# A change to a kernel

A Trainium2 kernel in raw Bass. Each change is traced through the code before it is run; then its result is given, and at the end why.

## The inputs

From the reference program:

~~~python
kernel_name = 'mk_gnn_preln_d4_gnn_r8_113cc4'
~~~

The reference program's inputs, by name, type and shape:

~~~text
x: float32 [12500, 64]
src: int32 [400000]
dst: int32 [400000]
edge_weight: float32 [400000]
L0_gnn_W1: float32 [128, 64]
L0_gnn_b1: float32 [64]
L0_gnn_W2: float32 [64, 64]
L0_gnn_b2: float32 [64]
L1_gnn_W: float32 [64, 64]
L1_gnn_b: float32 [64]
L2_gnn_W1: float32 [128, 64]
L2_gnn_b1: float32 [64]
L2_gnn_W2: float32 [128, 64]
L2_gnn_b2: float32 [64]
L3_gnn_W_self: float32 [64, 64]
L3_gnn_b_self: float32 [64]
L3_gnn_W_neigh: float32 [64, 64]
L3_gnn_b_neigh: float32 [64]
~~~

## The kernel

This version passes the check below. Parts that the changes do not touch are left out, as marked.

~~~python
import concourse.bass as bass
from concourse import mybir
from contextlib import ExitStack
N, E, D = 12500, 400000, 64
P = 128
TILES = -(-N // P)
ROWS = P * TILES
LANE = E // P
K = 25
R = 5
BLOCKS = LANE // K
ITERS = BLOCKS // R
# ... lines 13 to 31 left out
NT = 7
NGROUPS = TILES // NT
SG = 512
GMAX = 880
UG = 4
UNITS = GMAX // UG
# ... lines 38 to 41 left out
BEYOND = 2.0 * E
def build(nc, x, src, dst, edge_weight, l0_w1, l0_b1, l0_w2, l0_b2, l1_w, l1_b,
          l2_w1, l2_b1, l2_w2, l2_b2, l3_ws, l3_bs, l3_wn, l3_bn, out):
    f32, bf16, i32, u8 = mybir.dt.float32, mybir.dt.bfloat16, mybir.dt.int32, mybir.dt.uint8
# ... lines 46 to 48 left out
    assert (E + TILES * (SG - 1)) // SG <= GMAX and UNITS % 4 == 0 and GMAX * SG * RW == P * 440 * ZERO_COLS
    ctx = ExitStack()
    with ctx:
        def sb(name, shape, dt=f32):
            return ctx.enter_context(nc.sbuf_tensor(name, shape, dt))
# ... lines 54 to 56 left out
        def sem(name):
            if name not in sems:
                sems[name] = ctx.enter_context(nc.semaphore(name))
            return sems[name]
        def dram(name, shape, dt=f32):
            return nc.dram_tensor(name, shape, dt).ap()
        tab_edge_a = dram("tab_edge_a", (ROWS, D))
        tab_edge_b = dram("tab_edge_b", (ROWS, D))
        x_pad = dram("x_pad", (ROWS, D))
        counts = [dram(f"counts{h}", (BLOCKS, P, RH, P), u8) for h in range(2)]
        agg = dram("agg", (ROWS, D))
        k_lin, r_lin = dram("k_lin", (E,)), dram("r_lin", (E,))
        kr = dram("kr", (NCHUNK + 1, 2 * CH))
        keep_lin, mark_lin = dram("keep_lin", (P * P,)), dram("mark_lin", (P * P,))
        chunk_lin = dram("chunk_lin", (P, P), i32)
        tab_last = dram("tab_last", (ROWS, D))
        edge_rows = dram("edge_rows", (E, D))
# ... lines 74 to 80 stand in the diff
        X = sb("X", [P, TILES, D])
        HM = sb("HM", [P, 2, TILES, D])
        H, M = HM[:, 0, :, :], HM[:, 1, :, :]
        dst_f = sb("dst_f", [P, LANE])
        keep = sb("keep", [P, LANE])
        RF = sb("RF", [P, 2 * R * K * D])
        half = R * K * D
        ring = RF[:, 0:half].rearrange("p (r k f) -> p r k f", r=R, k=K)
        fill = RF[:, half:2 * half].rearrange("p (r k f) -> p r k f", r=R, k=K)
        idx = sb("idx", [P, R, K], i32)
        idx2 = sb("idx2", [P, R, K], i32)
        rblk, qblk = sb("rblk", [P, R, K]), sb("qblk", [P, R, K])
        wblk = sb("wblk", [P, R, K])
        mblk = sb("mblk", [P, 2, K])
        rtwice = sb("rtwice", [P, K, 2], bf16)
        inrank, atbase = sb("inrank", [P, K]), sb("atbase", [P, K])
# ... lines 97 to 102 stand in the diff
        eqw = sb("eqw", [P, 2, 4, P])
        hq, hr, ht = (sb(n, [P, PIVOTS]) for n in ("hq", "hr", "ht"))
        hi = sb("hi", [P, PIVOTS], i32)
        pivot = sb("pivot", [P, PIVOTS])
        ident = sb("ident", [P, P])
        before = sb("before", [P, P])
        earlier = sb("earlier", [P, P])
        iota_i = sb("iota_i", [P, P], i32)
        iota_b = sb("iota_b", [P, P], bf16)
        colp_i = sb("colp_i", [P, 2], i32)
        lane0 = sb("lane0", [P, 1])
        spare = sb("spare", [P, 1])
        ones = sb("ones", [P, P])
        two_eye = sb("two_eye", [P, D])
        row128_i = sb("row128_i", [P, 1], i32)
# ... lines 118 to 122 left out
        cix = sb("cix", [P, R], i32)
        node128T = sb("node128T", [P, BLOCKS])
        lastT = sb("lastT", [P, BLOCKS], i32)
# ... lines 126 to 132 left out
        node_i = sb("node_i", [P, TILES + 1], i32)
        chunk_f = sb("chunk_f", [P, TILES + 1])
        chunk_i = sb("chunk_i", [P, TILES + 1], i32)
# ... lines 136 to 142 left out
        start_i = sb("start_i", [P, TILES], i32)
        end_i = sb("end_i", [P, TILES], i32)
        fix_i = sb("fix_i", [P, 1], i32)
        first_i = sb("first_i", [P, 1], i32)
        prev_i = sb("prev_i", [P, 1], i32)
# ... lines 148 to 154 left out
        zero_row = sb("zero_row", [P, D])
        lane_init = sb("lane_init", [P, D])
        bad = sb("bad", [P, 2])
        bad_i = sb("bad_i", [1, 1], i32)
        c_dst, c_src = sb("c_dst", [P, 1], i32), sb("c_src", [P, 1], i32)
        c_w, c_dst_f, c_next, c_rank, c_after, c_new, c_step = (
            sb(n, [P, 1]) for n in ("c_w", "c_dst_f", "c_next", "c_rank", "c_after", "c_new", "c_step"))
        c_pos, c_home = sb("c_pos", [P, 1], i32), sb("c_home", [P, 1], i32)
# ... lines 163 to 169 left out
        base, iota_p = kp[:, 0:TILES], kp[:, P:2 * P]
# ... lines 171 to 179 left out
        m_words = M.rearrange("p t f -> p (t f)")
# ... lines 181 to 212 left out
        same = hT[:, 0, :].bitcast(bf16)[:, 0:K * K].rearrange("p (a b) -> p a b", b=K)
# ... lines 214 to 216 left out
        keepg = flat(crow[:, :, :])[:, 0:GMAX]
        UC = UG * SUB_ROWS
# ... lines 219 to 222 left out
        running = [RF[:, run_at + k * UG * D:run_at + (k + 1) * UG * D].rearrange("p (g f) -> p g f", f=D)
# ... lines 224 to 240 left out
        def wait(e, name, n):
            if not (isinstance(n, int) and n <= 0):
                e.wait_ge(sem(name), n)
# ... lines 244 to 260 left out
        def bcast(ap2, n=D):
            return ap2.unsqueeze(2).broadcast_to([P, ap2.shape[1], n])
        def brow3(b, n):
            return b.unsqueeze(1).broadcast_to([P, n, D])
        SUB = [range(a, min(a + 4, NT)) for a in range(0, NT, 4)]
        assert len(SUB) % 2 == 0 and TILES == NT * NGROUPS
        MM = {n: k * NGROUPS * len(SUB) for k, n in enumerate(("ab", "gcn", "hop1", "hop2", "last"))}
        def batches(name, g):
            return [(MM[name] + g * len(SUB) + q, q % 2, [g * NT + t for t in ts]) for q, ts in enumerate(SUB)]
        def mm_tables(name):
            return {"ab": [(H, w_ab[:, :])], "gcn": [(M, w_gcn[:, :])],
                    "hop1": [(H, w_hop1[:, 0, :]), (M, w_hop1[:, 1, :])],
                    "hop2": [(H, w_hop2[:, 0, :]), (M, w_hop2[:, 1, :])],
                    "last": [(H, w_last[:, 0, :]), (M, w_last[:, 1, :])]}[name]
# ... lines 275 to 309 left out
        def norm_vector(e, chain, g):
            ts = slice(g * NT, (g + 1) * NT)
            xs, h, m = X[:, ts, :], H[:, ts, :], M[:, ts, :]
            mean, var = stat["mean"][:, ts], stat["var"][:, ts]
            chain(e.tensor_reduce(out=mean, in_=xs, op=ALU.add, axis=AX.X))
            chain(e.tensor_scalar(mean, mean, 1.0 / D, None, ALU.mult))
            chain(e.tensor_tensor(h, xs, bcast(mean), ALU.subtract))
            chain(e.tensor_tensor(m, h, h, ALU.mult))
            e.tensor_reduce(out=var, in_=m, op=ALU.add, axis=AX.X).then_inc(sem("var"), 1)
        def norm_rest(e, chain, l, g):
            ts = slice(g * NT, (g + 1) * NT)
# ... lines 321 to 323 left out
            chain(e.scalar_tensor_tensor(out=h, in0=h, scalar=0.0, in1=bcast(rstd), op0=ALU.max, op1=ALU.mult))
        def norm_scalar(e, l, g):
            ts = slice(g * NT, (g + 1) * NT)
# ... lines 327 to 329 left out
        def divide_steps(e, val, n, q=None, r=None, t=None, ti=None):
            if q is None:
                q, r, t, ti = hq[:, 0:n], hr[:, 0:n], ht[:, 0:n], hi[:, 0:n]
            yield e.tensor_scalar(ti, val, 1.0 / TILES, None, ALU.mult)
            yield e.tensor_copy(q, ti)
            yield e.scalar_tensor_tensor(out=r, in0=q, scalar=-float(TILES), in1=val, op0=ALU.mult, op1=ALU.add)
            yield e.tensor_scalar(t, r, 0.0, None, ALU.is_lt)
            yield e.tensor_tensor(q, q, t, ALU.subtract)
            yield e.scalar_tensor_tensor(out=r, in0=t, scalar=float(TILES), in1=r, op0=ALU.mult, op1=ALU.add)
            yield e.tensor_scalar(t, r, float(TILES), None, ALU.is_ge)
            yield e.tensor_tensor(q, q, t, ALU.add)
            yield e.scalar_tensor_tensor(out=r, in0=t, scalar=-float(TILES), in1=r, op0=ALU.mult, op1=ALU.add)
# ... lines 342 to 344 left out
        def onehot_steps(e, name, base, groups):
            for g in groups:
                k = g % HBUF
                wait(e, name + "_used", base + g - HBUF + 1)
                for c in range(HG):
                    j = g * HG + c
                    yield e.tensor_scalar(oh_q[:, k, c, :], iota_b[:, :], hq[:, j:j + 1], None, ALU.is_equal)
                    last = e.tensor_scalar(oh_r[:, k, c, :], iota_b[:, 0:TILES], hr[:, j:j + 1], None, ALU.is_equal)
# ... lines 353 to 355 left out
        def onehots(e, name, base, groups):
            for _ in onehot_steps(e, name, base, groups):
                pass
        def count_tensor(e, name, base, groups, first):
            for g in range(groups):
                k = g % HBUF
                wait(e, name + "_made", base + g + 1)
# ... lines 363 to 368 left out
        raw_src = RF[:, 0:half][:, 0:LANE].bitcast(i32)
        raw_w = RF[:, 0:half][:, LANE:2 * LANE]
        raw_dst = keep[:, :].bitcast(i32)
        SGRP = PIVOTS // HG
        SITERS = LANE // PIVOTS
        def unsorted(e):
            e.wait_ge(sem("judged"), 1)
            return e.If(e.value_load(bad_i[0:1, 0:1], min_val=0, max_val=2 * E) > 0)
# ... lines 377 to 380 left out
        def sort_vector(e):
            ch = Chain(e, "v_loop")
            def count(i):
                divide(e, ch, dst_f[:, bass.ds(i * PIVOTS, PIVOTS)], PIVOTS)
# ... lines 385 to 393 left out
            ch(e.tensor_tensor_scan(out=stat["incl"][:, :], data0=ones[:, 0:TILES], data1=stat["deg"][:, :],
                                    initial=0.0, op0=ALU.mult, op1=ALU.add))
# ... lines 396 to 404 left out
            def column(c):
                wait(e, "g_settled", c)
                gate(e)
                ch(e.tensor_copy(c_dst[:, :], raw_dst[:, bass.ds(c, 1)]))
                ch(e.tensor_copy(c_src[:, :], raw_src[:, bass.ds(c, 1)]))
                ch(e.tensor_copy(c_w[:, :], raw_w[:, bass.ds(c, 1)]))
# ... lines 411 to 414 left out
                ch(e.scalar_tensor_tensor(out=match[:, 0, :], in0=pa[:, :], scalar=c_dst_f[:, 0:1],
                                          in1=earlier[:, :], op0=ALU.is_equal, op1=ALU.mult,
                                          accum_out=c_rank[:, :]))
                ch(e.scalar_tensor_tensor(out=match[:, 1, :], in0=pa[:, :], scalar=c_dst_f[:, 0:1],
                                          in1=before[:, :], op0=ALU.is_equal, op1=ALU.mult,
                                          accum_out=c_after[:, :]))
                ch(e.tensor_scalar(c_after[:, :], c_after[:, :], 0.0, None, ALU.is_gt))
                ch(e.tensor_tensor(c_step[:, :], spare[:, :], c_dst_f[:, :], ALU.subtract))
                ch(e.tensor_tensor(c_step[:, :], c_step[:, :], c_after[:, :], ALU.mult))
# ... lines 424 to 448 left out
        def sort_gpsimd(e):
# ... lines 450 to 454 left out
            e.dma_start(places[ROWS:ROWS + P, :], zero_row[:, 0:1]).then_inc(sem("g_moved"), 16)
            e.wait_ge(sem("g_moved"), 64)
            def column(c):
                wait(e, "g_column", c + 1)
                gate(e)
                e.indirect_dma_start(out=c_next[:, :], out_offset=None, in_=places[:, :],
                                     in_offset=bass.IndirectOffsetOnAxis(ap=c_dst[:, 0:1], axis=0))\
# ... lines 462 to 464 left out
                for table, where, value in ((e_dst, c_pos, c_dst), (e_src, c_pos, c_src),
                                            (e_weight, c_pos, c_w), (places, c_home, c_new)):
                    e.indirect_dma_start(out=table[:, :],
                                         out_offset=bass.IndirectOffsetOnAxis(ap=where[:, 0:1], axis=0),
                                         in_=value[:, :], in_offset=None).then_inc(sem("g_put"), 16)
# ... lines 470 to 482 left out
        def gather_slot(e, i, r, table):
# ... lines 484 to 488 left out
            for j in range(K):
                e.indirect_dma_start(out=ring[:, r, j, :], out_offset=None, in_=table[:, :],
                                     in_offset=bass.IndirectOffsetOnAxis(ap=idx[:, r, j:j + 1], axis=0))\
                    .then_inc(sem(f"moved{r}"), 16)
        def gather_keys(e, i, r):
            wait(e, f"indexed{r}", i * 32 + 16)
            gate(e)
            e.indirect_dma_start(out=crow[:, r, :], out_offset=None, in_=kr[:, :],
                                 in_offset=bass.IndirectOffsetOnAxis(ap=cix[:, r:r + 1], axis=0))\
                .then_inc(sem(f"moved{r}"), 16)
        def index_load(e, i, r):
            e.dma_start(idx[:, r, :], src_l[:, bass.ds((i * R + r) * K, K)])\
                .then_inc(sem("first_indices" if isinstance(i, int) else f"indexed{r}"), 16)
        def key_index_load(e, i, r):
            e.dma_start(cix[:, r:r + 1], chunk_lin[bass.ds(i * R + r, 1), :].rearrange("u v -> v u"),
# ... lines 504 to 513 left out
        def pass_store(e, b, i, r):
            wait(e, "scanned", b + 1)
            e.dma_start(lrows(edge_rows)[:, bass.ds(b * K, K), :], ring[:, r, :, :])\
                .then_inc(sem(f"stored{r}"), 16)
        def pair_onehots(e, to, values, m):
            n = values.shape[1]
            return e.tensor_tensor(to[:, 0:n // 2, :, :],
                                   number[:, 0:m, :].unsqueeze(1).broadcast_to([P, n // 2, m, 2]),
                                   values.rearrange("p (g k) -> p g k", k=2).unsqueeze(2).broadcast_to([P, n // 2, m, 2]),
                                   ALU.is_equal)
        def row_onehots(e, to, twice, m):
            n = twice.shape[1]
            return e.tensor_tensor(to[:, 0:n, :].rearrange("p k (q h) -> p k q h", h=2),
                                   iota_b[:, 0:m].rearrange("p (q h) -> p q h", h=2).unsqueeze(1)
                                   .broadcast_to([P, n, m // 2, 2]),
                                   twice.unsqueeze(2).broadcast_to([P, n, m // 2, 2]), ALU.is_equal)
        def load_masks(e, chain, i, r):
            chain(e.tensor_copy(mblk[:, 0, :], keep[:, bass.ds((i * R + r) * K, K)]))
        def scan_columns(e, chain, buf, b, r, mask, op0, op1, cols, other=None, meanwhile=iter(())):
            for n, j in enumerate(cols):
                prev = buf[:, r, j - 1, :] if j else buf[:, (r - 1) % R, K - 1, :]
                if isinstance(b, int) and b + j == 0:
                    prev = zero_row[:, :]
# ... lines 537 to 558 left out
        def dense_sync(e, l):
            wait(e, "planed", l * NGROUPS + 1)
            def group(g, u):
# ... lines 562 to 564 left out
                e.dma_start(scan_k[u][0:D, :], keep_lin[bass.ds(g * (GB * P), GB * P)]
                            .rearrange("(a n) -> a n", a=1).partition_broadcast(D)).then_inc(sem(f"keep_in{u}"), 16)
                for s, (h, a, nr) in enumerate(SLICES):
# ... lines 568 to 572 left out
                    e.dma_start(narrow[s % BYTE_BUFS][:, 0:GB * nr * P].rearrange("p (b c) -> p b c", b=GB),
                                counts[h][bass.ds(g * GB, GB), :, a:a + nr, :].rearrange("b q r k -> q b (r k)"))\
# ... lines 575 to 578 left out
            e.dma_start(M, nrows(agg)).then_inc(sem("agg_in"), 16)
        def dense_tensor(e, l):
# ... lines 581 to 603 left out
            def group(g, u):
# ... lines 605 to 607 left out
                for s, (h, a, nr) in enumerate(SLICES):
                    if isinstance(g, int) and g == 0:
                        wait(e, "planed", l * NGROUPS + min(h * RH + a + nr, TILES - 1) // NT + 1)
# ... lines 611 to 657 left out
        def dense_vector(e, l, add_bias=None):
            def scan(g, u):
# ... lines 660 to 666 left out
                e.tensor_tensor_scan(out=scan_t[u][0:D, :], data0=scan_k[u][0:D, :], data1=bk[0][0:D, :],
                                     initial=0.0 if first else scan_t[1 - u][0:D, GB * P - 1:GB * P],
                                     op0=ALU.mult, op1=ALU.add).then_inc(sem("rows_scanned"), 1)
# ... lines 670 to 680 left out
        def dense_gpsimd(e, l):
            for g in range(DG):
                e.wait_ge(sem("rows_out"), l * DG + g + 1)
                for k in range(GB):
                    e.indirect_dma_start(out=agg[:, :],
                                         out_offset=bass.IndirectOffsetOnAxis(ap=lastT[:, g * GB + k:g * GB + k + 1], axis=0),
                                         in_=out_rows[g % 2][:, k, :], in_offset=None,
                                         bounds_check=ROWS - 1, oob_is_err=False).then_inc(sem(f"scattered{g % 2}"), 16)
# ... lines 689 to 702 left out
        def fix_gpsimd(e, l):
            for r in range(R):
                e.wait_ge(sem(f"stored{r}"), 16 * ITERS * (l + 1))
            e.indirect_dma_start(out=fixrow[:, :], out_offset=None, in_=edge_rows[:, :],
                                 in_offset=bass.IndirectOffsetOnAxis(ap=fix_i[:, 0:1], axis=0))\
                .then_inc(sem("fix_read"), 16)
            e.wait_ge(sem("fix_vector"), 3)
            e.indirect_dma_start(out=edge_rows[:, :], out_offset=bass.IndirectOffsetOnAxis(ap=fix_i[:, 0:1], axis=0),
                                 in_=fixrow[:, :], in_offset=None).then_inc(sem("fix_written"), 16)
            e.wait_ge(sem("fix_written"), 16 * (l + 1))
            e.wait_ge(sem("cleared"), l + 1)
            for t in range(TILES):
                e.indirect_dma_start(out=M[:, t, :], out_offset=None, in_=edge_rows[:, :],
                                     in_offset=bass.IndirectOffsetOnAxis(ap=end_i[:, t:t + 1], axis=0),
                                     bounds_check=E - 1, oob_is_err=False).then_inc(sem(f"node_rows{t // (2 * NT)}"), 16)
        def first_rows_gpsimd(e, k, table):
            for t in range(TILES):
                if k and t % NT == 0:
                    e.wait_ge(sem("table_made"), t // NT + 1)
                e.indirect_dma_start(out=first_rows[:, :],
                                     out_offset=bass.IndirectOffsetOnAxis(ap=start_i[:, t:t + 1], axis=0),
                                     in_=H[:, t, :], in_offset=None,
                                     bounds_check=E - 1, oob_is_err=False).then_inc(sem("placed"), 16)
            if k:
                e.wait_ge(sem("tab4"), 16 * NGROUPS)
            e.indirect_dma_start(out=lane_init[:, :], out_offset=None, in_=table[:, :],
                                 in_offset=bass.IndirectOffsetOnAxis(ap=first_i[:, 0:1], axis=0))\
# ... lines 730 to 734 left out
            e.wait_ge(sem("lane_placed"), 16 * (k + 1))
        def load_fill(e, l, i, r):
            if not isinstance(i, int):
                wait(e, f"filled{l}", i * R + (r - R + 2))
                gate(e)
            e.dma_start(fill[:, r, :, :], lrows(first_rows)[:, bass.ds((i * R + r) * K, K), :])\
                .then_inc(sem(f"first{r}"), 16)
        MAXQ = [list(range(a, min(a + 8, K))) for a in range(0, K, 8)]
        NQ = len(MAXQ)
        assert NQ % 2 == 0
        def pairs(cols):
            return [cols[a:a + 2] for a in range(0, len(cols), 2)]
        FILLQ = [list(range(a, min(a + 8, K))) for a in range(0, K, 8)]
# ... lines 748 to 753 stand in the diff
            with e.Fori(1, UNITS // 4) as j:
                for k in range(4):
                    body(j * 4 + k, k)
        def in_bank(j):
            return fill_banks[j // 8][:, j % 8 * D:(j % 8 + 1) * D] if j < K - 1 else tail[:, :]
        block = ctx.enter_context(nc.Block())
        def store_table(e, l, table):
            for g in range(NGROUPS):
                ts = slice(g * NT, (g + 1) * NT)
                e.wait_ge(sem("table_made"), g + 1)
                e.dma_start(nrows(table)[:, ts, :], H[:, ts, :]).then_inc(sem(f"tab{l}"), 16)
        @block.sync
        def _(e):
# ... lines 767 to 769 left out
            e.wait_ge(sem("zero_row"), 1)
            e.dma_start(x_pad[N:ROWS, :], zero_row[0:ROWS - N, :]).then_inc(sem("x_copied"), 16)
# ... lines 772 to 791 left out
            e.dma_start(src_i.bitcast(i32), src_l).then_inc(sem("src_in"), 16)
# ... lines 793 to 806 left out
            for g in range(NGROUPS):
                ts = slice(g * NT, (g + 1) * NT)
                e.wait_ge(sem("ab_made"), g + 1)
                e.dma_start(nrows(tab_edge_b)[:, ts, :], M[:, ts, :]).then_inc(sem("tab0"), 16)
# ... lines 811 to 814 left out
            e.dma_start(chunk_lin, chunkk.bitcast(i32)).then_inc(sem("virtual_out"), 16)
# ... lines 816 to 835 left out
            def body4(i):
                for r in range(R):
                    b = i * R + r
                    wait(e, "messages", (i * R + (r - R + 1)) * NF)
                    gate(e)
                    wait(e, "targets", i * R + (r - R + 1))
                    gate(e)
                    load_fill(e, 4, i, r)
                    for to, of in ((rblk, lanes(r_lin)), (qblk, lanes(q_lin)), (wblk, w_l)):
                        e.dma_start(to[:, r, :], of[:, bass.ds(b * K, K)]).then_inc(sem(f"first{r}"), 16)
            loop(e, body4)
            for r in range(R):
                e.wait_ge(sem(f"moved{r}"), 16 * ITERS * (2 * K + 1))
            def unit(u, k):
                wait(e, "unit_summed", u - 3)
                gate(e)
                e.dma_start(rows4[k].rearrange("p (g c) f -> p g (c f)", c=SUB_ROWS),
# ... lines 853 to 858 stand in the diff
            e.dma_start(out[(P - 1) * TILES:N, :].rearrange("(p t) f -> p t f", p=1), X[P - 1:P, 0:LAST_ROWS, :])\
                .then_inc(sem("x_out"), 16)
            e.wait_ge(sem("x_out"), 32)
        @block.gpsimd
        def _(e):
            chain = Chain(e, "g_chain")
            chain(e.memset(ident[:, :], 0.0))
            chain(e.memset(before[:, :], 1.0))
            chain(e.memset(earlier[:, :], 1.0))
            chain(e.affine_select(out=ident[:, :], in_=ident[:, :], compare_op=ALU.not_equal, fill=1.0,
                                  base=0, pattern=[[-1, P]], channel_multiplier=1))
            chain(e.affine_select(out=before[:, :], in_=before[:, :], compare_op=ALU.is_gt, fill=0.0,
                                  base=0, pattern=[[1, P]], channel_multiplier=-1))
            chain(e.affine_select(out=earlier[:, :], in_=earlier[:, :], compare_op=ALU.is_gt, fill=0.0,
                                  base=0, pattern=[[-1, P]], channel_multiplier=1))
            chain(e.iota(iota_i[:, :], pattern=[[1, P]], base=0, channel_multiplier=0))
            chain(e.iota(colp_i[:, 0:1], pattern=[[0, 1]], base=0, channel_multiplier=LANE))
            chain(e.iota(row128_i[:, :], pattern=[[0, 1]], base=0, channel_multiplier=P))
# ... lines 877 to 883 stand in the diff
                sort_gpsimd(e)
            e.sem_inc(sem("ordered"), 1)
            e.wait_ge(sem("chunked"), 1)
            for t in range(TILES + 1):
                e.indirect_dma_start(out=chunks[:, t, 0:CHUNK].bitcast(i32), out_offset=None,
                                     in_=e_dst.rearrange("(c k) o -> c (k o)", k=CHUNK),
                                     in_offset=bass.IndirectOffsetOnAxis(ap=chunk_i[:, t:t + 1], axis=0))\
                    .then_inc(sem("chunks_in"), 16)
            e.wait_ge(sem("tab0"), 16 * NGROUPS)
            e.wait_ge(sem("placeable"), 1)
            for r in range(AHEAD):
                gather_slot(e, 0, r, tab_edge_b)
            e.wait_ge(sem("tab_a"), 16)
# ... lines 897 to 910 left out
                dense_gpsimd(e, l)
            first_rows_gpsimd(e, 1, tab_last)
            e.wait_ge(sem("records_zeroed"), 48)
            def body4(i):
                for r in range(R):
                    wait(e, "messages", (i * R + r) * NF + NF)
                    gate(e)
                    wait(e, "targets", i * R + (r + 1))
                    gate(e)
                    for j in range(K):
                        e.indirect_dma_start(out=records[:, :],
                                             out_offset=bass.IndirectOffsetOnAxis(ap=idx2[:, r, j:j + 1], axis=0),
                                             in_=msgs[r][:, j, :], in_offset=None).then_inc(sem(f"moved{r}"), 16)
# ... lines 924 to 934 stand in the diff
            e.memset(fill[:, :, :, :], 0.0).then_inc(sem("fill_clear"), 1)
            e.memset(w_diag[:, :], 0.0).then_inc(sem("fill_clear"), 1)
            chain(e.memset(zero_row[:, :], 0.0))
            e.sem_inc(sem("zero_row"), 1)
            e.wait_ge(sem("const"), 1)
            chain(e.tensor_copy(iota_b[:, :], iota_i[:, :]))
            chain(e.tensor_copy(lane0[:, :], colp_i[:, 0:1]))
            chain(e.tensor_copy(laneg[:, :], laneg_i[:, :]))
            chain(e.tensor_copy(ident_b[:, :], ident[:, :]))
            chain(e.memset(cnt, 0.0))
            chain(e.tensor_copy(spare[:, :], colp_i[:, 1:2]))
            chain(e.memset(ones[:, :], 1.0))
            chain(e.memset(carryT[:, :], 0.0))
# ... lines 948 to 950 left out
            chain(e.tensor_copy(number[:, :, :], iota_b[:, :].unsqueeze(2).broadcast_to([P, P, 2])))
# ... lines 952 to 955 left out
            def take_ab(p, t, n):
                e.tensor_tensor(H[:, t, :], p[:, :, 0:D], brow3(bias["e1"][:, :], n), ALU.add)
                return e.tensor_copy(M[:, t, :], p[:, :, D:2 * D])
# ... lines 959 to 970 left out
            chain(e.tensor_tensor(keep[:, 1:LANE], dst_f[:, 1:LANE], dst_f[:, 0:LANE - 1], ALU.is_equal))
# ... lines 972 to 977 left out
            chain(e.tensor_scalar(oh_flat[:, 0:LANE], dst_f[:, :], col["first"][:, 0:1], 0.0, ALU.is_equal, ALU.add,
# ... lines 979 to 981 left out
            chain(e.tensor_tensor(col["cont"][:, :], col["first"][:, :], col["prev"][:, :], ALU.is_equal))
            chain(e.tensor_scalar(col["whole"][:, :], col["cnt"][:, :], float(LANE), None, ALU.is_equal))
            chain(e.tensor_tensor(col["k"][:, :], col["whole"][:, :], col["cont"][:, :], ALU.mult))
            chain(e.tensor_scalar(col["contL"][:, :], col["cont"][:, :], 2.0, -1.0, ALU.mult, ALU.add))
            chain(e.tensor_scalar(col["contL"][:, :], col["contL"][:, :], FULL, None, ALU.mult))
            chain(e.tensor_tensor_scan(out=stat["incl"][:, :], data0=ones[:, 0:TILES], data1=hist[:, :],
                                       initial=0.0, op0=ALU.mult, op1=ALU.add))
# ... lines 989 to 993 left out
            chain(e.tensor_scalar(krowL[:, :], krow[:, :], 2.0, -1.0, ALU.mult, ALU.add))
            chain(e.tensor_scalar(krowL[:, :], krowL[:, :], FULL, None, ALU.mult))
# ... lines 996 to 1000 left out
            def place_nodes():
                e.wait_ge(sem("chunks_in"), 16 * (TILES + 1))
                mc = chunks[:, 0:TILES + 1, 0:CHUNK]
                chain(e.tensor_tensor(mc, mc.bitcast(i32), bcast(node_f[:, :], CHUNK), ALU.is_lt))
                chain(e.tensor_reduce(out=edge0[:, :], in_=mc, op=ALU.add, axis=AX.X))
                chain(e.scalar_tensor_tensor(out=edge0[:, :], in0=chunk_f[:, :], scalar=float(CHUNK), in1=edge0[:, :],
                                             op0=ALU.mult, op1=ALU.add))
                chain(e.tensor_tensor(stat["deg"][:, :], edge0[:, 1:TILES + 1], edge0[:, 0:TILES], ALU.subtract))
                chain(e.tensor_scalar(stat["has"][:, :], stat["deg"][:, :], 0.0, None, ALU.is_gt))
                chain(e.tensor_scalar(stat["tmp"][:, :], stat["has"][:, :], -BEYOND, BEYOND, ALU.mult, ALU.add))
                chain(e.tensor_tensor(start_i[:, :], stat["tmp"][:, :], edge0[:, 0:TILES], ALU.add))
                chain(e.scalar_tensor_tensor(out=end_i[:, :], in0=stat["tmp"][:, :], scalar=-1.0,
# ... lines 1013 to 1018 left out
            chain(e.tensor_copy(src_v, src_i.bitcast(i32)))
            for ins in divide_steps(e, src_v, LANE, src_q, src_r, src_i, src_i.bitcast(i32)):
                chain(ins)
            chain(e.scalar_tensor_tensor(out=src_v, in0=dst_f[:, :], scalar=float(P), in1=src_q,
                                         op0=ALU.mult, op1=ALU.add))
# ... lines 1024 to 1026 left out
            def virtual_rows():
# ... lines 1028 to 1033 left out
                chain(e.scalar_tensor_tensor(out=stat["mean"][:, :], in0=stat["var"][:, :], scalar=-float(P),
                                             in1=stat["mean"][:, :], op0=ALU.mult, op1=ALU.add))
                chain(e.tensor_copy(uv[:, 0, :], stat["var"][:, :]))
                chain(e.tensor_copy(uv[:, 1, :], stat["mean"][:, :]))
                for g in range(NGROUPS // 2):
                    ts = slice(g * 2 * NT, (g + 1) * 2 * NT)
# ... lines 1040 to 1044 left out
                chain(e.tensor_tensor_scan(out=nodek, data0=ones[:, :], data1=mark,
                                           initial=0.0, op0=ALU.mult, op1=ALU.add))
                chain(e.tensor_copy(col["tot"][:, :], nodek[:, P - 1:P]))
                e.sem_inc(sem("rows_vector"), 1)
                chain(e.tensor_scalar(keepk, mark, -1.0, 1.0, ALU.mult, ALU.add))
# ... lines 1050 to 1055 left out
                chain(e.tensor_scalar(tgtk, tgtk, float(NCHUNK), None, ALU.min))
                chain(e.tensor_copy(chunkk.bitcast(i32), tgtk))
                e.sem_inc(sem("rows_vector"), 1)
                chain(e.tensor_scalar(node128, nodek, float(P), None, ALU.mult))
                chain(e.tensor_scalar(tgtk, nodek, -SKIP, None, ALU.add))
                e.wait_ge(sem("virtual_out"), 64)
                chain(e.tensor_tensor(tgtk, tgtk, lastk, ALU.mult))
# ... lines 1063 to 1105 left out
            def scan_steps(chain, buf, b, r, mask, op0, op1, cols, other=None):
                for n, j in enumerate(cols):
                    prev = buf[:, r, j - 1, :] if j else buf[:, (r - 1) % R, K - 1, :]
                    if isinstance(b, int) and b + j == 0:
                        prev = zero_row[:, :]
# ... lines 1111 to 1121 left out
            def masks_of(b, r):
                chain = loop_chain
                chain(e.tensor_copy(masks[:, r, 0, :], keep[:, bass.ds(b * K, K)]))
                chain(e.tensor_scalar(masks[:, r, 1, :], masks[:, r, 0, :], 2.0, -1.0, ALU.mult, ALU.add))
                chain(e.tensor_scalar(masks[:, r, 1, :], masks[:, r, 1, :], FULL, None, ALU.mult))
            def fill_steps(b, r, i):
                wait(e, f"first{r}", i * 16 + 16)
                gate(e)
                return scan_steps(fill_chain, fill, b, r, masks[:, r, 0, :], ALU.mult, ALU.add, range(K))
            def open_slot(b, r, i):
# ... lines 1132 to 1136 left out
                e.tensor_scalar(ckey[:, :], crow[:, r, 0:CH], node128T[:, bass.ds(b, 1)], None, ALU.subtract)\
# ... lines 1138 to 1144 left out
            def slot0(b, r, i, nb, nr, ni):
                filling = iter(())
                loop_chain(e.tensor_copy(lane_keys[:, :, :, :], qr[:, :, bass.ds(b * K, K)].unsqueeze(3)
# ... lines 1148 to 1191 left out
            chain(e.memset(M, 0.0))
            e.sem_inc(sem("cleared"), 1)
# ... lines 1194 to 1200 left out
            def planes(g):
                ts = slice(g * NT, (g + 1) * NT)
                h, rest, high, mid = H[:, ts, :], M[:, ts, :], hi_mid[:, ts, 0:D], hi_mid[:, ts, D:2 * D]
# ... lines 1204 to 1210 left out
            def update0(g):
                ts = slice(g * NT, (g + 1) * NT)
                h, m, xs = H[:, ts, :], M[:, ts, :], X[:, ts, :]
                e.wait_ge(sem(f"node_rows{g // 2}"), 16 * 2 * NT)
                chain(e.tensor_tensor(m, m, brow3(bias["e2"][:, :], NT), ALU.add))
                chain(e.tensor_tensor(h, m, m, ALU.subtract))
                chain(e.scalar_tensor_tensor(out=h.bitcast(i32), in0=h, scalar=0.0, in1=bcast(stat["has"][:, ts]),
                                             op0=ALU.is_equal, op1=ALU.mult))
                chain(e.tensor_tensor(m, m, xs, ALU.add))
                chain(e.copy_predicated(xs, h.bitcast(i32), m))
                norm_vector(e, chain, g)
            for g in range(NGROUPS + 1):
                if g < NGROUPS:
                    update0(g)
                if g:
                    norm_rest(e, chain, 1, g - 1)
                    ts = slice((g - 1) * NT, g * NT)
                    chain(e.tensor_tensor(H[:, ts, :], H[:, ts, :], bcast(stat["nsrc"][:, ts]), ALU.mult))
                    planes(g - 1)
            dense_vector(e, 0)
            def take_gcn(p, t, n):
                h, xs = H[:, t, :], X[:, t, :]
                chain(e.tensor_tensor(h, p, brow3(bias["gcn"][:, :], n), ALU.add))
                chain(e.scalar_tensor_tensor(out=h, in0=h, scalar=0.01, in1=h, op0=ALU.mult, op1=ALU.max))
# ... lines 1235 to 1244 left out
            def nodes(l, name, factor, take, norm):
                e.wait_ge(sem("agg_in"), 16 * l)
                for g in range(NGROUPS + 2):
                    if g < NGROUPS:
                        ts = slice(g * NT, (g + 1) * NT)
                        chain(e.tensor_tensor(M[:, ts, :], M[:, ts, :], bcast(stat[factor][:, ts]), ALU.mult))
# ... lines 1251 to 1271 left out
            def bins():
                n, g, at0 = fix_i[0:TILES, :], col["tot"][0:TILES, :], col["offs"][0:TILES, :]
                e.wait_ge(sem("bins_tensor"), 2)
                chain(e.tensor_scalar(n, pa[0:TILES, 0:1], SG - 1.0, None, ALU.add))
                chain(e.tensor_scalar(n, n, 9, None, ALU.logical_shift_right))
                chain(e.tensor_copy(g, n))
                chain(e.tensor_scalar(groups_before, before[0:TILES, 0:TILES], g, None, ALU.mult))
                chain(e.tensor_scalar(groups_own, ident[0:TILES, 0:TILES], g, None, ALU.mult))
                chain(e.memset(many, float(SG)))
                e.sem_inc(sem("bins_vector"), 1)
                e.wait_ge(sem("bins_tensor"), 3)
                chain(e.tensor_copy(at0, hist[0:TILES, 0:1]))
                for a in range(7):
                    chain(e.tensor_scalar(by_group[0:TILES, a * P:(a + 1) * P], iota_b[0:TILES, :], float(a * P), at0,
                                          ALU.add, ALU.is_equal))
                e.sem_inc(sem("bins_vector"), 1)
# ... lines 1288 to 1296 stand in the diff
                e.wait_ge(sem("bins_tensor"), 4)
                chain(e.tensor_scalar(keepg[:, 0:512], tp[0][:, :], 0.0, None, ALU.is_equal))
                chain(e.tensor_scalar(keepg[:, 512:GMAX], tp[1][:, 0:GMAX - 512], 0.0, None, ALU.is_equal))
            bins()
            add_bias("last")
            def body4(i):
                for r in range(R):
                    b = i * R + r
                    load_masks(e, loop_chain, i, r)
                    wait(e, f"first{r}", i * 64 + (16 * ITERS + 64))
                    gate(e)
                    for q, cols in enumerate(FILLQ):
                        wait(e, "messages", b * NF + (q + 1 - NF))
                        gate(e)
                        for j in cols:
                            prev = in_bank(j - 1) if j else in_bank(K - 1)
                            if isinstance(b, int) and b + j == 0:
                                prev = zero_row[:, :]
                            loop_chain(e.scalar_tensor_tensor(out=in_bank(j), in0=prev, scalar=mblk[:, 0, j:j + 1],
                                                              in1=fill[:, r, j, :], op0=ALU.mult, op1=ALU.add))
# ... lines 1317 to 1320 left out
                    loop_chain(e.tensor_copy(rtwice[:, :, :], rs.unsqueeze(2).broadcast_to([P, K, 2])))
                    rb = rtwice[:, :, 0]
                    loop_chain(e.tensor_tensor(same, rb.unsqueeze(2).broadcast_to([P, K, K]),
                                               rb.unsqueeze(1).broadcast_to([P, K, K]), ALU.is_equal))
                    loop_chain(e.tensor_tensor(ahead, same, tri, ALU.mult))
                    loop_chain(e.tensor_reduce(out=inrank[:, :], in_=ahead, op=ALU.add, axis=AX.X))
                    wait(e, "based", b)
                    gate(e)
                    loop_chain(row_onehots(e, oh_lane, rtwice[:, :, :], TILES))
                    loop_chain(e.tensor_tensor(at, oh_lane, base.unsqueeze(1).broadcast_to([P, K, TILES]), ALU.mult))
                    e.sem_inc(sem("looked"), 1)
                    loop_chain(e.tensor_reduce(out=atbase[:, :], in_=at, op=ALU.add, axis=AX.X))
                    wait(e, f"moved{r}", i * (16 * K) + 16 * ITERS * (K + 1))
                    gate(e)
                    loop_chain(e.tensor_tensor(idx2[:, r, :], atbase[:, :], inrank[:, :], ALU.add))
                    loop_chain.clear()
                    e.sem_inc(sem("targets"), 1)
# ... lines 1338 to 1344 stand in the diff
                gate(e)
                wait(e, "unit_summed", u - 1)
                gate(e)
                e.tensor_tensor(ohs4[k % 2], iota_p.unsqueeze(1).broadcast_to([P, UC, P]),
                                rows4[k][:, :, D:D + 1].broadcast_to([P, UC, P]), ALU.is_equal)\
                    .then_inc(sem("unit_onehot"), 1)
            def unit_running(u, k):
# ... lines 1352 to 1358 stand in the diff
                    if isinstance(u, int) and u + g == 0:
                        prev = zero_row[:, :]
                    loop_chain(e.scalar_tensor_tensor(out=running[k % 2][:, g, :], in0=prev, scalar=keep4[:, g:g + 1],
                                                      in1=bk[k % 2][:, g * D:(g + 1) * D], op0=ALU.mult, op1=ALU.add))
                loop_chain.clear()
                e.sem_inc(sem("unit_running"), 1)
            def unit(u, k):
                unit_onehots(u, k)
                if not (isinstance(u, int) and u == 0):
                    unit_running(u - 1, (k - 1) % 4)
            units(e, unit)
# ... lines 1370 to 1376 stand in the diff
            e.sem_inc(sem("x_final"), 1)
        @block.scalar
        def _(e):
            zero = RF[:, half:2 * half].rearrange("p (c f) -> p c f", f=D)
            firsts = iter(range(0, LANE, R * K))
            def zero_part(c):
                e.dma_start(lrows(first_rows)[:, c:c + R * K, :], zero).then_inc(sem("zeroed"), 16)
            e.wait_ge(sem("fill_clear"), 1)
            e.wait_ge(sem("x_in"), 16)
            for _ in range(7):
                zero_part(next(firsts))
            for g in range(NGROUPS + 1):
                if g < NGROUPS:
# ... lines 1390 to 1407 left out
            def slot0(b, i, r, u, used):
                wait(e, "keys_turned", b + 1)
                gate(e)
                e.activation(kb[:, r % 2, :, :, :].rearrange("p a k h -> p (a k) h"),
                             kp[:, 0:2 * P].unsqueeze(2).broadcast_to([P, 2 * P, 2]), ACT.Copy)\
# ... lines 1413 to 1429 left out
                for h in range(2):
                    e.dma_start(counts[h][bass.ds(b, 1), :, :, :].rearrange("b q r k -> q (b r k)"),
# ... lines 1432 to 1438 left out
                          j * (R * 32) + ((s + 1) // 2 - 3) * 32)
            e.wait_ge(sem("degrees"), 2)
            e.activation(stat["nsrc"][:, :], stat["nsrc"][:, :], ACT.Sqrt).then_inc(sem("rooted"), 1)
            for g in range(NGROUPS):
                norm_scalar(e, 1, g)
            for l, name, norm in ((1, "gcn", 2), (2, "hop1", None), (3, "hop2", 3)):
                e.wait_ge(sem("zero_tile"), 1)
                part = slice((l - 1) * 147, min(l * 147, 440))
                e.dma_start(records.rearrange("(p c k) f -> p c (k f)", p=P, c=440)[:, part, :],
                            zero_tile.unsqueeze(1).broadcast_to([P, part.stop - part.start, ZERO_COLS]))\
                    .then_inc(sem("records_zeroed"), 16)
                dense_scalar(e, l - 1)
                for g in range(NGROUPS):
# ... lines 1452 to 1457 stand in the diff
                    wait(e, f"moved{r}", i * (16 * K) + 16 * ITERS * (K + 1))
                    gate(e)
                    wait(e, f"first{r}", i * 64 + (16 * ITERS + 64))
                    gate(e)
                    e.activation(msgs[r][:, :, D:D + 1], qblk[:, r, :].unsqueeze(2), ACT.Copy)
                    for q, cols in enumerate(FILLQ):
                        wait(e, "filled4", b * NF + (q + 1))
                        gate(e)
                        for j in cols:
                            last = e.activation(msgs[r][:, j, 0:D], in_bank(j), ACT.Copy, scale=wblk[:, r, j:j + 1])
                        last.then_inc(sem("messages"), 1)
            loop(e, body4)
# ... lines 1470 to 1478 stand in the diff
        def _(e):
            e.wait_ge(sem("const"), 1)
            e.wait_ge(sem("checked"), 1)
            for c in range(2):
                last = e.matmul(pb[0:1, 0:1], bad[:, c:c + 1], ones[:, 0:1], start=c == 0, stop=c == 1)
            last.then_inc(sem("bad_counted"), 1)
            with unsorted(e):
                sort_tensor(e)
            count_tensor(e, "hd", 0, PGRP, True)
            e.wait_ge(sem("counted"), 1)
            e.matmul(pa[:, 0:1], before[:, :], col["tot"][:, :], start=True, stop=True)
            e.matmul(pb[0:D, :], col["k"][:, 0:1].broadcast_to([P, D]), ident[:, :], start=True, stop=True)\
                .then_inc(sem("offset"), 1)
# ... lines 1492 to 1494 left out
            for g in range(NGROUPS // 2):
                e.wait_ge(sem("rows_vector"), g + 1)
                for k in range(2 * NT):
                    last = e.matmul(pa[:, :], mark_u[:, k // 2, :, k % 2], mark_v[:, k // 2, :, k % 2], start=g + k == 0,
                                    stop=g == NGROUPS // 2 - 1 and k == 2 * NT - 1, skip_group_check=True)
# ... lines 1500 to 1582 left out
            e.matmul(base, before[:, :], stat["incl"][:, :], start=True, stop=False, skip_group_check=True)
            e.matmul(base, many, groups_before, start=False, stop=True, skip_group_check=True)\
# ... lines 1585 to 1587 left out
            e.matmul(tp[1][:, 0:GMAX - 512], ones[0:TILES, :], by_group[0:TILES, 512:GMAX], start=True, stop=True)\
                .then_inc(sem("bins_tensor"), 1)
            def body4(i):
                for r in range(R):
                    wait(e, "looked", i * R + (r + 1))
                    gate(e)
                    for j in range(K):
                        last = halves(base, ident_b, oh_lane[:, j, :], False, j == K - 1)
# ... lines 1596 to 1628 left out
~~~

## The check

Each version is built for the chip and then run in the instruction-level simulator with its race detector on. The run must end, and the outputs must be finite and agree with the reference within bounds. A version can fail by a data race, a semaphore race, a deadlock, NaN or inf, wrong values, a read of memory that it has not written, or a refusal by the build. The simulator fills memory that was never written with NaN and refuses most reads of bytes that still belong to an earlier tile. The race detector takes semaphore waits and drains, with what follows from them, as order. Queue order serves between TensorE's matmuls and transposes, except in the row-tile case below; on another engine it does not order a compute instruction's write after an earlier compute instruction's read, whatever the distance. It also counts as data races, when nothing orders them, two engines on one PSUM bank and 32-partition quadrant, reads included; two matmuls from different row tiles of one tiling mode into one bank and quadrant; and two Pool instructions in which different Q7 cores both read or both write the same 16 partitions, the cores being counted from each operand's start partition. A wait on an engine's compute instruction covers its earlier compute instructions. Most reads of SBUF or PSUM bytes last written under another tensor's name are refused, padding included.

## Change 1, to the kernel above

~~~diff
--- before.py
+++ after.py
@@ -74,7 +74,8 @@
         first_rows = dram("first_rows", (E, D))
         q_lin = dram("q_lin", (E,))
         records = dram("records", (GMAX * SG, RW))
-        sums = dram("sums", (P * GMAX, D))
+        sums = dram("sums", (P * (GMAX + 1), D))
+        by_lane = sums.rearrange("(p g) f -> p g f", p=P)
         e_src, e_dst = dram("e_src", (E, 1), i32), dram("e_dst", (E, 1), i32)
         e_weight = dram("e_weight", (E, 1))
         places = dram("places", (ROWS + P, 1))
@@ -97,6 +98,7 @@
         keep4 = sb("keep4", [P, UG])
         ident_b = sb("ident_b", [P, P], bf16)
         laneg_i = sb("laneg_i", [P, 1], i32)
+        endg_i = sb("endg_i", [P, TILES], i32)
         laneg = sb("laneg", [P, 1])
         dupjunk = sb("dupjunk", [P, 2, 4, P], bf16)
         hT = sb("hT", [P, 2, 512])
@@ -748,6 +750,13 @@
         NF = len(FILLQ)
         fill_banks = (tp[0], tp[1], om[0])
         assert K == 8 * len(fill_banks) + 1
+        def fetch(e, mine):
+            e.wait_ge(sem("cleared"), 2)
+            for k in range(2):
+                e.wait_ge(sem(f"running_out{k}"), 16 * UNITS // 2 + 16 * (1 - k))
+            for t in mine:
+                g = e.value_load(endg_i[0:1, t:t + 1], min_val=0, max_val=GMAX)
+                e.dma_start(M[:, t:t + 1, :], by_lane[:, bass.ds(g, 1), :]).then_inc(sem(f"rows_in{t // (4 * NT)}"), 16)
         def units(e, body):
             for k in range(4):
                 body(k, k)
@@ -853,6 +862,7 @@
                             records[bass.ds(u * (UG * SG), UG * SG), :]
                             .rearrange("(g p c) f -> p g (c f)", g=UG, p=P)).then_inc(sem(f"rows_in{k}"), 16)
             units(e, unit)
+            fetch(e, range(1, TILES, 3))
             e.wait_ge(sem("x_final"), 1)
             e.dma_start(out[0:(P - 1) * TILES, :].rearrange("(p t) f -> p t f", t=TILES), X[0:P - 1, :, :])\
                 .then_inc(sem("x_out"), 16)
@@ -877,7 +887,7 @@
             chain(e.iota(colp_i[:, 1:2], pattern=[[0, 1]], base=ROWS, channel_multiplier=1))
             chain(e.memset(prev_i[:, :], -1))
             chain(e.iota(node_i[:, :], pattern=[[1, TILES + 1]], base=0, channel_multiplier=TILES))
-            chain(e.iota(laneg_i[:, :], pattern=[[0, 1]], base=0, channel_multiplier=GMAX))
+            chain(e.iota(laneg_i[:, :], pattern=[[0, 1]], base=0, channel_multiplier=GMAX + 1))
             e.sem_inc(sem("const"), 1)
             e.wait_ge(sem("copied"), 48)
             with unsorted(e):
@@ -924,11 +934,11 @@
             loop(e, body4)
             e.wait_ge(sem("cleared"), 2)
             for k in range(2):
-                e.wait_ge(sem(f"running_out{k}"), 16 * UNITS // 2)
-            for t in range(TILES):
+                e.wait_ge(sem(f"running_out{k}"), 16 * UNITS // 2 + 16 * (1 - k))
+            for t in range(0, TILES, 3):
                 e.indirect_dma_start(out=M[:, t, :], out_offset=None, in_=sums[:, :],
-                                     in_offset=bass.IndirectOffsetOnAxis(ap=end_i[:, t:t + 1], axis=0),
-                                     bounds_check=P * GMAX - 1, oob_is_err=False).then_inc(sem(f"node_rows{t // (2 * NT)}"), 16)
+                                     in_offset=bass.IndirectOffsetOnAxis(ap=end_i[:, t:t + 1], axis=0))\
+                    .then_inc(sem(f"node_rows{t // (2 * NT)}"), 16)
         @block.vector
         def _(e):
             chain = Chain(e, "v_chain")
@@ -1288,9 +1298,12 @@
                 own, ends = stat["var"][:, :], stat["mean"][:, :]
                 chain(e.tensor_copy(own, pa[:, 0:TILES]))
                 chain(e.tensor_tensor(ends, own, pb[:, 0:TILES], ALU.add))
-                chain(e.tensor_scalar(ends, ends, laneg[:, 0:1], -1.0, ALU.add, ALU.add))
-                chain(e.tensor_scalar(own, own, 0.0, None, ALU.is_equal))
-                chain(e.scalar_tensor_tensor(out=end_i[:, :], in0=own, scalar=BEYOND, in1=ends, op0=ALU.mult, op1=ALU.add))
+                chain(e.tensor_scalar(ends, ends, -1.0 - GMAX, None, ALU.add))
+                chain(e.tensor_scalar(own, own, 0.0, None, ALU.is_gt))
+                chain(e.tensor_tensor(ends, ends, own, ALU.mult))
+                chain(e.tensor_scalar(ends, ends, float(GMAX), None, ALU.add))
+                chain(e.tensor_copy(endg_i[:, :], ends))
+                chain(e.tensor_scalar(end_i[:, :], ends, laneg[:, 0:1], None, ALU.add))
                 chain(e.tensor_tensor(tri, iota_b[:, 0:K].unsqueeze(1).broadcast_to([P, K, K]),
                                       iota_b[:, 0:K].unsqueeze(2).broadcast_to([P, K, K]), ALU.is_lt))
                 chain(e.tensor_copy(iota_p, iota_b[:, :]))
@@ -1338,7 +1351,6 @@
             loop(e, body4)
             e.wait_ge(sem("based"), BLOCKS)
             e.wait_ge(sem(f"moved{R - 1}"), 16 * ITERS * (2 * K + 1))
-            chain(e.memset(M, 0.0))
             e.sem_inc(sem("cleared"), 1)
             def unit_onehots(u, k):
                 wait(e, f"rows_in{k}", (u - k) * 4 + 16)
@@ -1352,7 +1364,7 @@
                 loop_chain(e.tensor_copy(keep4[:, :], keepg[:, bass.ds(u * UG, UG)]))
                 wait(e, "unit_summed", u + 1)
                 gate(e)
-                wait(e, f"running_out{k % 2}", (u - k % 2) * 8)
+                wait(e, f"running_out{k % 2}", (u - k % 2) * 8 + 16 * (1 - k % 2))
                 gate(e)
                 for g in range(UG):
                     prev = running[k % 2][:, g - 1, :] if g else running[1 - k % 2][:, UG - 1, :]
@@ -1370,7 +1382,10 @@
             unit_running(UNITS - 1, 3)
             for g in range(NGROUPS + 1):
                 if g < NGROUPS:
-                    e.wait_ge(sem(f"node_rows{g // 2}"), 2 * 16 * 2 * NT)
+                    mine = len([t for t in range(g // 2 * 2 * NT, (g // 2 + 1) * 2 * NT) if t % 3 == 0])
+                    e.wait_ge(sem(f"node_rows{g // 2}"), 16 * (2 * NT + mine))
+                    others = len([t for t in range(g // 4 * 4 * NT, min((g // 4 + 1) * 4 * NT, TILES)) if t % 3])
+                    e.wait_ge(sem(f"rows_in{g // 4}"), 16 * (UNITS // 4 + others))
                     e.sem_inc(sem("aggregated"), 1)
                 if g:
                     mm_vector(e, "last", g - 1, D, take_add)
@@ -1452,6 +1467,8 @@
                     mm_scalar(e, name, g)
                     if norm is not None:
                         norm_scalar(e, norm, g)
+            e.wait_ge(sem("zero_row"), 1)
+            e.dma_start(by_lane[:, GMAX:GMAX + 1, :], zero_row[:, :].unsqueeze(1)).then_inc(sem("running_out0"), 16)
             def body4(i):
                 for r in range(R):
                     b = i * R + r
@@ -1470,9 +1487,10 @@
             def unit(u, k):
                 wait(e, "unit_running", u + 1)
                 gate(e)
-                e.dma_start(sums.rearrange("(p g) f -> p g f", p=P)[:, bass.ds(u * UG, UG), :], running[k % 2])\
+                e.dma_start(by_lane[:, bass.ds(u * UG, UG), :], running[k % 2])\
                     .then_inc(sem(f"running_out{k % 2}"), 16)
             units(e, unit)
+            fetch(e, range(2, TILES, 3))
             for g in range(NGROUPS):
                 mm_scalar(e, "last", g)
         @block.tensor
~~~

### Trace

1. Hunks in order.
- `sums` grows to `P * (GMAX + 1)` rows; `by_lane` views it as [128, 881, 64].
- `endg_i` [128, 98] i32 is added, 392 bytes per partition.
- `fetch` is added: waits on `cleared`, `running_out0/1`, then a `value_load` and one DMA into `M[:, t:t+1, :]` per tile, incrementing `rows_in{t // 28}`.
- Sync calls `fetch` for t = 1, 4, ..., 97.
- `laneg_i` steps by GMAX + 1.
- Gpsimd gathers only t = 0, 3, ..., 96, without a bounds check, and waits 16 more on `running_out0`.
- `bins` computes `endg_i` and `end_i` anew.
- `chain(e.memset(M, 0.0))` goes.
- `unit_running` waits 16 more on `running_out0`.
- Vector's final waits change.
- Scalar writes a zero row before `body4`, stores through `by_lane`, and calls `fetch` for t = 2, 5, ..., 95.

2. Do the new indices name the right rows? The passing form gave row p*880 + before + own - 1. Now `ends` = before + own - 1 - 880, multiplied by the mask own > 0, plus 880. A bin with own = 3 and before = 10 gives (13 - 881)*1 + 880 = 12, its last group. A bin with own = 0 gives 880, the added row. `end_i` adds p*881 from `laneg`; the largest value is 127*881 + 880 = 112767, below 112768 rows and exact in fp32. The dropped bounds check therefore has nothing left to skip.

3. `value_load(endg_i[0:1, t:t+1])` reads partition 0 and uses that g for all 128 partitions. Does `ends` depend on the partition? A group is shared by all partitions: `keepg[:, bass.ds(u * UG, UG)]` and `bk` hold group g in the same columns on every partition, while the one-hot over `iota_p` spreads q over partitions. `groups_own` is `ident` scaled by the bin count g, and `groups_before` is `before` scaled by it, so the quantities are per bin. The matmuls that fill `pa` and `pb` are among the lines left out. The old formula put the whole lane dependence in `laneg`, so a result uniform over partitions is what the shared group layout requires. Partition 0 serves.

4. Shapes: `by_lane[:, bass.ds(g, 1), :]` is [128, 1, 64], and `M[:, t:t+1, :]` is the same. The zero-row source `zero_row[:, :].unsqueeze(1)` is [128, 1, 64] against `by_lane[:, GMAX:GMAX+1, :]`. Partitions stay in dim 0 on the SBUF side. g lies in 0..880, as `max_val=GMAX` states.

5. Is the zero row written before it is read? Vector's memset is chained ahead of `sem_inc(sem("zero_row"), 1)`, and scalar waits for 1. The DMA adds 16 to `running_out0`. All readers wait for 16*110 + 16 = 1776 on `running_out0` and 1760 on `running_out1`. `running_out0` receives one zero-row DMA and the 110 even units, exactly 1776; the odd units give 1760. Every group 0..879 and the zero row have landed.

6. Could a `running_out0` wait be met by a mixture of DMAs? At u = 0 the wait is 16, and only the zero-row DMA has been issued, because store 0 waits `unit_running` >= 1. At u = 2 the wait is 32: zero row and store 0 are the only ones issued, since store 2 needs `unit_running` 3, so both must be complete. At u = 100 the wait is 816, i.e. zero row plus 50 stores, units 0..98. At u = 218 it is 1760, zero row plus 109. For odd u = 219, k = 3, the wait is 218*8 = 1744 = 109 stores. The Trainium skill's DMA page says an intermediate value does not tell which bytes have landed; here each threshold equals the whole sum that can have been issued.

7. `rows_in{k}` is now shared by unit loads and fetches. Unit loads give 55*16 = 880 on each of k = 0..3. `unit_onehots` waits (u - k)*4 + 16: u = k gives 16, u = k + 108 gives 448, u = k + 216 gives 880. Could a fetch increment meet one of these early? `fetch` first waits for both full `running_out` totals; store 219 follows vector's `unit_running(219)`, which follows all `unit_onehots`. All unit loads were consumed by then. No overlap.

8. Final counts. For g = 0..3, `others` counts t in 0..27 with t % 3 nonzero: 18, so the wait is 16*73 = 1168; sync supplies t = 1..25 (9 tiles) and scalar t = 2..26 (9). For g = 12, 13 the range is 84..97: 9 others (85, 86, 88, 89, 91, 92, 94, 95, 97), sync five, scalar four. `node_rows0`: t = 0, 3, 6, 9, 12 is five, wait 16*(14 + 5); the first 14 come from `fix_gpsimd`. Group 1, 14..27: 15, 18, 21, 24, 27, five. All sums are full totals, so increments from two queues cannot satisfy them early. Tile range 7g..7g+6 lies inside both windows.

9. The memset removal. It formerly zeroed rows that the bounds check skipped; now all 98 tiles are written: t % 3 = 0 by gpsimd, 1 by sync, 2 by scalar. It also stood between earlier users of `M` and the gathers. `sem_inc(sem("cleared"), 1)` alone is not a completion signal for vector's datapath, which would be a suspicion. Every writer of `M`, though, also waits for the full `running_out` totals, which follow vector's later `unit_running` instructions; a wait on those covers earlier vector work. Tensor's earlier reads are covered by `based` and by `unit_summed`, which vector awaits. Message scatters are covered by sync's `moved{r}` waits ahead of the unit loads. The views laid over `M` are partly left out, yet any unit-phase use also ends before the totals.

10. `endg_i` is written by a chained vector copy in `bins`, before `body4`; sync and scalar read it after the running totals. `end_i` is likewise ahead of gpsimd's reads.

11. Deadlock: sync's `fetch` sits before `x_final`; scalar's sits after its own last store and before `mm_scalar`, whose matmuls need `aggregated`. Vector waits on DMAs whose issuers need only units already done. The cycle does not exist. Scalar's added `zero_row` wait was met at the kernel's start.

12. Build: 33 `value_load` calls on sync and 32 on scalar each yield a register value. Whether those registers are reused is not shown, and the Trainium skill does not say how many there are. The form itself matches `e.value_load(bad_i[0:1, 0:1], ...)`. New vector operands are fp32 SBUF, with i32 outputs as before; SBUF growth is 392 bytes and the total cannot be formed.

13. Weighing: no printed line yields a race, miscounted wait or wrong row. The riskiest new access is the register-addressed DMA into `M` after the memset's removal, closed by `e.wait_ge(sem(f"running_out{k}"), 16 * UNITS // 2 + 16 * (1 - k))`. What remains is a possible build refusal over registers. The forecast is that the version passes.

Verdict before the run: it passes the check (chance of passing: 81 in 100).

### Result

The version passed the check. It also gave the right result on a Trainium2 chip.

## Why change 1 passed

A near version failed with a data race:

~~~text
RaceCondition: Single-core race (core 0)
WRITE(sums) without proper synchronization with prior op WRITE(sums) that updates running_out0 to 16, but this WRITE only waited on running_out0 >= 0. Both are SDMA packets (numbered per (queue, engine) ring, over the whole run, in the order their producers registered them): prior is packets on HWDGE queue of Activation (qActDynamicHW) engines 0,1,2,3,4,5,6,7,8,9,10,11,12,13,14,15 (#403 on engine 0); current is packets on HWDGE queue of Activation (qActDynamicHW) engines 0,1,2,3,4,5,6,7,8,9,10,11,12,13,14,15 (#404 on engine 0): same ring (engine 0), but no packet from #403 up to (not including [cut]
[cut]
~~~

From that version to this one:

~~~diff
--- before.py
+++ after.py
@@ -754,5 +754,5 @@
             e.wait_ge(sem("cleared"), 2)
             for k in range(2):
-                e.wait_ge(sem(f"running_out{k}"), 16 * UNITS // 2 + 16)
+                e.wait_ge(sem(f"running_out{k}"), 16 * UNITS // 2 + 16 * (1 - k))
             for t in mine:
                 g = e.value_load(endg_i[0:1, t:t + 1], min_val=0, max_val=GMAX)
@@ -935,5 +935,5 @@
             e.wait_ge(sem("cleared"), 2)
             for k in range(2):
-                e.wait_ge(sem(f"running_out{k}"), 16 * UNITS // 2 + 16)
+                e.wait_ge(sem(f"running_out{k}"), 16 * UNITS // 2 + 16 * (1 - k))
             for t in range(0, TILES, 3):
                 e.indirect_dma_start(out=M[:, t, :], out_offset=None, in_=sums[:, :],
@@ -1365,5 +1365,5 @@
                 wait(e, "unit_summed", u + 1)
                 gate(e)
-                wait(e, f"running_out{k % 2}", (u - k % 2) * 8 + 16)
+                wait(e, f"running_out{k % 2}", (u - k % 2) * 8 + 16 * (1 - k % 2))
                 gate(e)
                 for g in range(UG):
@@ -1469,6 +1469,5 @@
                         norm_scalar(e, norm, g)
             e.wait_ge(sem("zero_row"), 1)
-            for k in range(2):
-                e.dma_start(by_lane[:, GMAX:GMAX + 1, :], zero_row[:, :].unsqueeze(1)).then_inc(sem(f"running_out{k}"), 16)
+            e.dma_start(by_lane[:, GMAX:GMAX + 1, :], zero_row[:, :].unsqueeze(1)).then_inc(sem("running_out0"), 16)
             def body4(i):
                 for r in range(R):
~~~

The added zero row of `sums` was the easiest place to break. Scalar now issues one DMA, `e.dma_start(by_lane[:, GMAX:GMAX + 1, :], zero_row[:, :].unsqueeze(1)).then_inc(sem("running_out0"), 16)`. No printed line writes that row again: the unit stores cover groups 0 to 879.

The near version issued it in `for k in range(2):`, once per semaphore, to the same bytes. Its message fits that pair: the prior WRITE(sums) brings `running_out0` to 16, the current one waited only on `running_out0 >= 0`, and the two are consecutive packets, #403 and #404, on the Activation queue. The message does not quote the lines, but no printed unit store can come first there. The deciding rule is from the message and the DMA page: two DMAs on one ring that write the same bytes are not ordered by the ring itself, and in the near version there was no wait on the first one's completion semaphore. Both writes carry zeros, so harm to a value on a chip is not shown.

With one DMA the waits had to lose 16 on the odd semaphore: `16 * (1 - k)` gives 1776 on `running_out0` (one zero row and 110 stores) and 1760 on `running_out1`. `unit_running` uses `16 * (1 - k % 2)` likewise. With the old `+ 16`, `running_out1` would end 16 short of its wait: a hang, not run.

The trace in hindsight. The forecast was right. Steps 5 and 6 decided it: they count one zero-row DMA on `running_out0`, 1776 and 1760 in total, and show that each wait equals all that can have been issued. Neither asks outright whether two writes of `sums` overlap, which is what broke the near version; the single DMA and the separate groups 0 to 879 answer it.



Step 3 rests on the left-out matmuls behind `pa` and `pb`, step 9 partly on left-out views over `M`, and step 11 on the left-out tensor-side waits for `aggregated`. Step 12 left the register supply for 65 `value_load` calls open; the build settles it. The correct result settles for this run that partition 0's index serves all partitions.

To carry over. When a change adds a DMA that signals more than one semaphore or loops over them, check that its destination is written once, and recount each wait on each semaphore separately, since a one-time increment belongs to only one of them.
